# A change to a kernel

A Trainium2 kernel in raw Bass. Each change is traced through the code before it is run; then its result is given, and at the end why.

## The inputs

From the reference program:

~~~python
kernel_name = 'mk_gnn_resnorm_d2_gnn_r32_e8f6f0'
~~~

The reference program's inputs, by name, type and shape:

~~~text
x: float32 [512, 256]
src: int32 [16384]
dst: int32 [16384]
edge_attr_512: float32 [16384, 512]
L0_gnn_m0_w: float32 [512, 256]
L0_gnn_m0_b: float32 [256]
L0_gnn_m1_w: float32 [256, 256]
L0_gnn_m1_b: float32 [256]
L0_gnn_m2_w: float32 [256, 256]
L0_gnn_m2_b: float32 [256]
L0_gnn_d0_w: float32 [256, 1024]
L0_gnn_d0_b: float32 [1024]
L0_gnn_d1_w: float32 [1024, 1024]
L0_gnn_d1_b: float32 [1024]
L0_gnn_d2_w: float32 [1024, 256]
L0_gnn_d2_b: float32 [256]
L0_gnn_ln1_g: float32 [256]
L0_gnn_ln1_b: float32 [256]
L0_gnn_ln2_g: float32 [256]
L0_gnn_ln2_b: float32 [256]
L1_gnn_Wq: float32 [256, 256]
L1_gnn_Wk: float32 [256, 256]
L1_gnn_Wv: float32 [256, 256]
L1_gnn_O_w: float32 [256, 256]
L1_gnn_O_b: float32 [256]
L1_gnn_ln1_w: float32 [256]
L1_gnn_ln1_b: float32 [256]
L1_gnn_f1_w: float32 [256, 512]
L1_gnn_f1_b: float32 [512]
L1_gnn_f2_w: float32 [512, 256]
L1_gnn_f2_b: float32 [256]
L1_gnn_ln2_w: float32 [256]
L1_gnn_ln2_b: float32 [256]
L1_gnn_gru_w_ih: float32 [256, 768]
L1_gnn_gru_w_hh: float32 [256, 768]
L1_gnn_gru_b_ih: float32 [768]
L1_gnn_gru_b_hh: float32 [768]
~~~

## The kernel

This version passes the check below. Parts that the changes do not touch are left out, as marked.

~~~python
from contextlib import ExitStack
import concourse.bass as bass
from concourse import mybir
F32 = mybir.dt.float32
F32R = mybir.dt.float32r
BF16 = mybir.dt.bfloat16
FP16 = mybir.dt.float16
I32 = mybir.dt.int32
ALU = mybir.AluOpType
ACT = mybir.ActivationFunctionType
AX_X = mybir.AxisListType.X
P = 128
N = 512
H = 256
E = 16384
EIN = 512
D = 1024
HEADS = 8
DH = H // HEADS
BLK = 512
TB = BLK // P
NBLK = E // BLK
KE = EIN // P
KH = H // P
KD = D // P
NC = N // P
LN_EPS = 1e-5
WINDOW = 4
PACK_BITS = 12
RSQRT_SEED = 0x5F3759DF - (1 << 22)
COLS = {}
# ... lines 32 to 45 left out
def gnn_kernel(nc, x_rows_d, edges_d, src_d, dst_d, w0_d, w1_d, w2_d, m2b_d, cols_d, rows_d, d0_d, d1_d, d2_d,
               wqk_d, wv_d, wo_d, f1_d, f2_d, wih_d, whh_d, out_d):
    ctx = ExitStack()
    with ctx:
        mem = [ctx]
        def sb(name, shape, dt=F32):
            return mem[0].enter_context(nc.sbuf_tensor(name, shape, dt))
        def sem(name):
            return ctx.enter_context(nc.semaphore(name))
        x_rows = sb("x_rows", [P, NC, H])
        cols = sb("cols", [P, NCOLS])
        d0_w = sb("d0_w", [P, KH, D])
        d1_w = sb("d1_w", [P, KD, D])
        count = sb("count", [P, NC, N])
        ident = sb("ident", [P, P])
# ... lines 61 to 97 left out
        res = sb("res", [P, NC, H])
        hat = sb("hat", [P, NC, H])
        stats = sb("stats", [P, NC, 6])
        mean_var = sb("mean_var", [P, NC, 2])
        half_var = sb("half_var", [P, NC])
        rstd = sb("rstd", [P, NC])
        sq = sb("sq", [P, NC])
        h_rows = sb("h_rows", [P, NC, H])
        skip = sb("skip", [P, NC, H])
# ... lines 107 to 112 stand in the diff
        d0_hi = sb("d0_hi", [P, KD, N], F32R)
        d0_lo = sb("d0_lo", [P, KD, N], F32R)
        d1_hi = sb("d1_hi", [P, KD, N], F32R)
        d1_lo = sb("d1_lo", [P, KD, N], F32R)
        d1w_hi = sb("d1w_hi", [P, 2, KD, P], F32R)
        d1w_lo = sb("d1w_lo", [P, 2, KD, P], F32R)
        d2w_hi = sb("d2w_hi", [P, KD, H], F32R)
        d2w_lo = sb("d2w_lo", [P, KD, H], F32R)
        sum_T = d_T[:, 0:KH]
        d2_w = d0_w[:].rearrange("p k (j n) -> p (k j) n", n=H)
# ... lines 123 to 128 left out
        wo = sb("wo", [P, KH, H])
        f1_w = sb("f1_w", [P, KH, 2 * H])
        f2_w = sb("f2_w", [P, 4, H])
        w_ih = sb("w_ih", [P, KH, 3 * H])
        w_hh = sb("w_hh", [P, KH, 3 * H])
        w_rz = sb("w_rz", [P, KH, 2 * H])
# ... lines 135 to 140 left out
        x1 = sb("x1", [P, NC, H])
        b_rz = sb("b_rz", [P, 2 * H])
        b_n = sb("b_n", [P, 2 * H])
# ... lines 144 to 146 left out
        f1_T = sb("f1_T", [P, 4, N])
        second_mem.close()
        node_mem.close()
        mem[0] = ctx
# ... lines 151 to 156 stand in the diff
            at, _ = COLS[name]
            return cols[:, at + i:at + i + 1]
# ... lines 159 to 164 stand in the diff
        w_loaded, m2b_loaded, idx_loaded = sem("w_loaded"), sem("m2b_loaded"), sem("idx_loaded")
        cols_loaded, early_loaded, rows_loaded = sem("cols_loaded"), sem("early_loaded"), sem("rows_loaded")
        d2_loaded, second_loaded = sem("d2_loaded"), sem("second_loaded")
        iota_ready, iota_cast = sem("iota_ready"), sem("iota_cast")
        ident_zero, ident_ready = sem("ident_zero"), sem("ident_ready")
        w_hi_done, w_split = sem("w_hi_done"), sem("w_split")
        idx_step = sem("idx_step")
        x_hi_done, x_lo_done = sem("x_hi_done"), sem("x_lo_done")
        l0_done, l1_done, l2_done = sem("l0_done"), sem("l1_done"), sem("l2_done")
        gelu0, gelu1, gelu2 = sem("gelu0"), sem("gelu1"), sem("gelu2")
        lo0_done, lo1_done, lo2_done = sem("lo0_done"), sem("lo1_done"), sem("lo2_done")
        m2_biased = sem("m2_biased")
        hot_ready, tile_summed = sem("hot_ready"), sem("tile_summed")
        count_out, count_step = sem("count_out"), sem("count_step")
        sum_scaled, sum_turned = sem("sum_scaled"), sem("sum_turned")
        hat_ready, hat_turned, act_ready = sem("hat_ready"), sem("hat_turned"), sem("act_ready")
        skip_ready = sem("skip_ready")
        d0_done, d1_done, d2_done = sem("d0_done"), sem("d1_done"), sem("d2_done")
        gelu_out, gelu_split = sem("gelu_out"), sem("gelu_split")
        d1w_hi_done, d1w_split = sem("d1w_hi_done"), sem("d1w_split")
        d2w_hi_done, d2w_split = sem("d2w_hi_done"), sem("d2w_split")
        qkv_done, qkv_out = sem("qkv_done"), sem("qkv_out")
        scores_ready, exp_done = sem("scores_ready"), sem("exp_done")
# ... lines 188 to 193 stand in the diff
        out_ready, out_stored = sem("out_ready"), sem("out_stored")
        dve_step = sem("dve_step")
        block = ctx.enter_context(nc.Block())
        def wait(eng, s, value):
# ... lines 198 to 200 left out
        ROUNDS = (NBLK - LEAD - 2) // WINDOW
        class Iteration:
            def __init__(self, b, rnd=None):
                self.b, self.rnd = b, rnd
                self.phase, self.par = b % WINDOW, b % 2
            def count(self, per_block, more=0):
                fixed = per_block * self.b + more
                return fixed if self.rnd is None else self.rnd * (WINDOW * per_block) + fixed
            def windows(self, per_window, more=0):
                fixed = per_window * (self.b // WINDOW) + more
                return fixed if self.rnd is None else self.rnd * per_window + fixed
            def first(self):
                return self.rnd is None and self.b == 0
            def has(self, back=0):
                return self.rnd is not None or 0 <= self.b - back < NBLK
# ... lines 216 to 228 left out
        def _(sp):
            def load_x(b, par, split):
                wait(sp, x_lo_done, split)
                src = edges_d[b] if isinstance(b, int) else edges_d[bass.ds(b, 1)].rearrange("a p n -> p (a n)")
                sp.dma_start(x_raw[:, par].rearrange("p k e -> p (k e)"), src).then_inc(x_loaded[par], 16)
            sp.dma_start(w_raw[:, 0:KE * H], w0_d).then_inc(w_loaded, 16)
            load_x(0, 0, 0)
            sp.dma_start(w_raw[:, KE * H:(KE + KH) * H], w1_d).then_inc(w_loaded, 16)
            sp.dma_start(w_raw[:, (KE + KH) * H:], w2_d).then_inc(w_loaded, 16)
            load_x(1, 1, 0)
            with sp.Fori(0, (NBLK - 2) // 2) as g:
                for par in range(2):
                    load_x(g * 2 + (2 + par), par, g * 4 + (2 + 2 * par))
            sp.wait_ge(tile_summed, E // P)
            sp.wait_ge(count_step, 1 + 8 * (NBLK // WINDOW))
            sp.dma_start(rows[:], rows_d.to_broadcast([P, NROWS])).then_inc(rows_loaded, 16)
            sp.wait_ge(d0_done, KD)
            sp.dma_start(d2_w, d2_d.rearrange("p (a b) -> p a b", b=H)).then_inc(d2_loaded, 16)
            sp.wait_ge(d1_done, KD)
            for dst, src in ((wqk, wqk_d), (wv, wv_d), (w_ih, wih_d), (w_hh, whh_d), (wo, wo_d), (f1_w, f1_d), (f2_w, f2_d)):
                sp.dma_start(dst[:].rearrange("p a b -> p (a b)"), src).then_inc(second_loaded, 16)
            for c in range(NC):
                sp.wait_ge(out_ready, c + 1)
                sp.dma_start(out_d[c], hat[:, c]).then_inc(out_stored, 16)
            sp.wait_ge(out_stored, 16 * NC)
        SECOND = 16 * 7
        @block.gpsimd
        def _(pool):
            pool.iota(iota_i[:], [[1, N]], base=0, channel_multiplier=0).then_inc(iota_ready, 1)
            pool.memset(ident[:], 0.0).then_inc(ident_zero, 1)
# ... lines 259 to 264 stand in the diff
            act.dma_start(dst_i[:], dst_d).then_inc(idx_loaded, 16)
            act.dma_start(cols[:], cols_d).then_inc(cols_loaded, 16)
            act.dma_start(m2b[:].rearrange("p a f -> p (a f)"), m2b_d.to_broadcast([P, 2 * H])).then_inc(m2b_loaded, 16)
            act.dma_start(x_rows[:].rearrange("p c f -> p (c f)"), x_rows_d).then_inc(early_loaded, 16)
            act.dma_start(d0_w[:].rearrange("p a b -> p (a b)"), d0_d).then_inc(early_loaded, 16)
            act.dma_start(d1_w[:].rearrange("p a b -> p (a b)"), d1_d).then_inc(early_loaded, 16)
            act.wait_ge(cols_loaded, 16)
            def edge(it):
                if it.has(1):
                    for h in range(2):
                        act.wait_ge(m2_biased, it.count(2, h - 1))
                        wait(act, lo2_done, it.count(2, h - 3))
                        nc.scalar.activation(m2[:, h], m2_in[:, h], ACT.Gelu)
                        wait(act, tile_summed, it.count(4, 2 * h - 6))
                        nc.scalar.activation(m2_hi[:, h], m2_in[:, h], ACT.Gelu).then_inc(gelu2, 1)
                if it.has():
                    for done, lo_done, read, out, out_hi, bank, bias, signal in (
                            (l0_done, lo0_done, l1_done, m0, m0_hi, bank0(it), "m0_b", gelu0),
                            (l1_done, lo1_done, l2_done, m1, m1_hi, bank1(it), "m1_b", gelu1)):
                        for m in range(KH):
                            act.wait_ge(done, it.count(2, m + 1))
                            wait(act, lo_done, it.count(2, m - 1))
                            nc.scalar.activation(out[:, m], ps[:, bank + m], ACT.Gelu, bias=col(bias, m))
                            wait(act, read, it.count(2, 0))
                            nc.scalar.activation(out_hi[:, m], ps[:, bank + m], ACT.Gelu,
                                                 bias=col(bias, m)).then_inc(signal, 1)
                if it.phase == 0 and it.has(1):
                    act.wait_ge(tile_summed, it.count(4, 0))
                    act.wait_ge(count_step, it.windows(8, -7))
# ... lines 294 to 338 stand in the diff
            act.wait_ge(scores_ready, 1)
            nc.scalar.activation(probs[:], probs[:], ACT.Exp, scale=float(DH) ** -0.5).then_inc(exp_done, 1)
# ... lines 341 to 352 stand in the diff
                if c:
                    act.wait_ge(cand_ready, c)
                    nc.scalar.activation(cand[:, c - 1], cand[:, c - 1], ACT.Tanh).then_inc(cand_tanh, 1)
            act.wait_ge(cand_ready, NC)
            nc.scalar.activation(cand[:, NC - 1], cand[:, NC - 1], ACT.Tanh).then_inc(cand_tanh, 1)
        @block.vector
        def _(dve):
# ... lines 360 to 364 left out
            def rest_x(par, half, hi):
                dve.wait_ge(x_hi_done, hi)
                ks = slice(2 * half, 2 * half + 2)
                nc.vector.tensor_tensor(x_lo[:, par, ks], x_raw[:, par, ks], x_hi[:, par, ks].bitcast(F32),
                                        ALU.subtract).then_inc(x_lo_done, 1)
            nc.vector.memset(count[:], 0.0).then_inc(count_step, 1)
            for n, (lo, hi) in enumerate((W0, W1, W2)):
                dve.wait_ge(w_loaded, 48)
                nc.vector.tensor_copy(w_hi[:, lo:hi], w_raw[:, lo:hi]).then_inc(w_hi_done, 1)
# ... lines 374 to 376 left out
                nc.vector.tensor_tensor(w_lo[:, lo:hi], w_raw[:, lo:hi], w_hi[:, lo:hi].bitcast(F32),
                                        ALU.subtract).then_inc(w_split, 1)
# ... lines 379 to 395 left out
            def hot(it, t):
                wait(dve, tile_summed, it.count(4, t - 7))
                at = bass.ds(it.count(4, t), 1)
# ... lines 399 to 406 left out
            def unpack(it, r):
                dve.wait_ge(count_out, it.windows(2, r - 1))
                dve.wait_ge(count_step, it.windows(8, 4 * r - 7))
                nc.vector.tensor_scalar(part[:, 0], packed[:, r], (1 << PACK_BITS) - 1, None,
                                        ALU.bitwise_and).then_inc(count_step, 1)
                nc.vector.tensor_scalar(part[:, 1], packed[:, r], PACK_BITS, None,
                                        ALU.logical_shift_right).then_inc(count_step, 1)
                for q in range(2):
                    dve.wait_ge(count_step, it.windows(8, 4 * r + q - 6))
                    s = 2 * q + r
                    nc.vector.tensor_tensor(count[:, s], count[:, s], part[:, q], ALU.add).then_inc(count_step, 1)
            def edge(it):
# ... lines 419 to 421 left out
                if it.has(1):
                    for h in range(2):
                        dve.wait_ge(l2_done, it.count(2, h - 1))
                        wait(dve, gelu2, it.count(2, h - 3))
                        nc.vector.tensor_tensor(m2_in[:, h], ps[:, (2 - bank0(it)) + h], m2b[:].rearrange("p a f -> p (a f)"),
                                                ALU.add).then_inc(m2_biased, 1)
# ... lines 428 to 438 left out
                if counted:
                    unpack(it, 0)
                if it.has():
                    rest(it, 0, gelu0, m0, m0_hi, m0_lo, lo0_done)
                    if more:
                        rest_x(nxt, 1, it.count(1, 2))
# ... lines 445 to 447 left out
                    hot(it, 2)
                    rest(it, 0, gelu1, m1, m1_hi, m1_lo, lo1_done)
                    hot(it, 3)
                    rest(it, 1, gelu1, m1, m1_hi, m1_lo, lo1_done)
# ... lines 452 to 520 stand in the diff
                    dve.wait_ge(d2w_hi_done, m - 2)
# ... lines 522 to 540 stand in the diff
            SPLIT = NC - 1
            def score_products(c):
                dve.wait_ge(qkv_out, 2 * c + 2)
                if c >= 2:
                    dve.wait_ge(prod_summed, c - 1)
                q = qk_rows[:, c, 0:H].rearrange("p (h a d) -> p h a d", h=HEADS, a=1).to_broadcast(pairs)
                k = qk_rows[:, c, H:2 * H].rearrange("p (a g d) -> p a g d", a=1, g=HEADS).to_broadcast(pairs)
                view = prod[:, c % 2].rearrange("p (d h g) -> p h g d", h=HEADS, g=HEADS)
                ins = nc.vector.tensor_tensor(view, q, k, ALU.mult)
                if c < SPLIT:
                    ins.then_inc(prod_ready, 1)
                else:
                    link(ins)
            def score_sums(c):
                dve.wait_ge(prod_summed, c + 1)
                part_sums = ps[:, SUMS[c % 2], 0:H].rearrange("p (d r) -> p r d", d=4)
                nc.vector.tensor_reduce(probs[:, c].rearrange("p h g -> p (h g)"), part_sums, AX_X,
                                        ALU.add).then_inc(score_read, 1)
# ... lines 559 to 572 left out
            nc.vector.tensor_tensor(flat, flat, each_g(top), ALU.subtract).then_inc(scores_ready, 1)
# ... lines 574 to 576 left out
            link(nc.vector.tensor_tensor(flat, flat, each_g(total), ALU.mult))
            for c in range(SPLIT):
                dve.wait_ge(prod_summed, max(SPLIT, SPLIT + c - 1))
                sm = probs[:, c].rearrange("p h (g a) -> p g h a", a=1).to_broadcast(pairs)
                v = v_rows[:, c].rearrange("p (g a d) -> p g a d", a=1, g=HEADS).to_broadcast(pairs)
                nc.vector.tensor_tensor(prod[:, c % 2].rearrange("p (g h d) -> p g h d", h=HEADS, g=HEADS), sm, v,
                                        ALU.mult).then_inc(prod_ready, 1)
            dve.wait_ge(prod_summed, SPLIT + 2)
            sm = probs[:, 3].rearrange("p h (a g) -> p h a g", a=1).to_broadcast([P, HEADS, DH, HEADS])
            v = v_rows[:, 3].rearrange("p (a g d) -> p a d g", a=1, g=HEADS).to_broadcast([P, HEADS, DH, HEADS])
            view = prod[:, 1].rearrange("p (h d g) -> p h d g", h=HEADS, d=DH)
            link(nc.vector.tensor_tensor(view, sm, v, ALU.mult))
            nc.vector.tensor_reduce(x1[:, 3].rearrange("p (h d) -> p h d", h=HEADS), view, AX_X,
# ... lines 590 to 611 stand in the diff
                dve.wait_ge(gn_ready, c + 1)
                dve.wait_ge(rz_sig, c + 1)
                link(nc.vector.tensor_tensor(gn[:, c, H:2 * H], gn[:, c, H:2 * H], rz[:, c, 0:H], ALU.mult))
                nc.vector.tensor_tensor(cand[:, c], gn[:, c, 0:H], gn[:, c, H:2 * H], ALU.add).then_inc(cand_ready, 1)
            def gru_out(c):
                dve.wait_ge(cand_tanh, c + 1)
                nc.vector.tensor_tensor(gn[:, c, 0:H], xp[:, c], cand[:, c], ALU.add)
                link(nc.vector.tensor_tensor(res[:, c], h_rows[:, c], cand[:, c], ALU.subtract))
                link(nc.vector.tensor_tensor(res[:, c], res[:, c], rz[:, c, H:2 * H], ALU.mult))
# ... lines 621 to 626 stand in the diff
                if 1 <= i < NC + 1:
# ... lines 628 to 637 stand in the diff
                at = ((0, KE, KE + KH)[n] + k) * H
                return part[:, at + m * P:at + (m + 1) * P]
            def passes(a_hi, a_lo, b_hi, b_lo):
                return (a_hi, b_hi), (a_hi, b_lo), (a_lo, b_hi)
            def layer(it, n, bank, hi, lo, chunks, free, free_count, in_ready, in_count, done):
                for m in range(KH):
                    wait(pe, free, it.count(*free_count(m)))
                    for k in range(chunks):
# ... lines 646 to 648 left out
                        ops = passes(w(n, k, m, w_hi), w(n, k, m, w_lo), hi[:, k], lo[:, k])
                        for i, (a, b) in enumerate(ops):
                            last = nc.tensor.matmul(ps[:, bank + m], a, b, start=(k == 0 and i == 0),
                                                    stop=(k == chunks - 1 and i == 2))
                    last.then_inc(done, 1)
            def sum_tile(it, t):
                par = 1 - it.par
                pe.wait_ge(hot_ready, it.count(4, t - 3))
                pe.wait_ge(lo2_done, it.count(2, t // 2 - 1))
# ... lines 658 to 660 left out
                if phase == 0 and t == 0 and not first:
                    pe.wait_ge(count_out, it.windows(2, 0))
                half, at = t // 2, (t % 2) * H
# ... lines 664 to 667 left out
                for r in range(2):
                    last = nc.tensor.matmul(ps[:, CNT + r], pack_hot[:, par, t, r * P:(r + 1) * P], dst_hot[:, par, t],
                                            start=(phase == 0 and t == 0), stop=(phase == WINDOW - 1 and t == TB - 1),
                                            skip_group_check=True)
                last.then_inc(tile_summed, 1)
            def messages(it):
                for t in range(TB):
                    h = t // 2
                    if t % 2 == 0:
                        pe.wait_ge(gelu0, it.count(2, h + 1))
                    if t == 0:
                        pe.wait_ge(lo1_done, it.count(2, 2))
                    out = ps[:, bank0(it) + h, (t % 2) * H:(t % 2 + 1) * H]
                    for k in range(KH):
                        e = slice(t * P, (t + 1) * P)
                        at = (KE + KH + k) * H
                        ops = passes(m1_hi[:, k, e], m1_lo[:, k, e], w_hi[:, at:at + H], w_lo[:, at:at + H])
                        for i, (a, b) in enumerate(ops):
                            last = nc.tensor.matmul(out, a, b, start=(k == 0 and i == 0), stop=(k == KH - 1 and i == 2))
                    if t % 2:
                        last.then_inc(l2_done, 1)
            def edge(it):
# ... lines 690 to 697 left out
                if it.has():
                    if it.first():
                        pe.wait_ge(w_split, 3)
                    layer(it, 1, bank1(it), m0_hi, m0_lo, KH, m2_biased, lambda m: (2, m - 1),
                          lambda k: [(lo0_done, it.count(2, k + 1))], None, l1_done)
# ... lines 703 to 706 left out
                    messages(it)
            iterations(pe, edge)
            def turn(src, k, c, out):
                return nc.tensor.transpose(out, src, ident[:])
# ... lines 711 to 754 stand in the diff
                                                stop=(k == KD - 1 and i == 2))
                last.then_inc(d1_done, 1)
            pe.wait_ge(d2w_split, 2)
# ... lines 758 to 773 stand in the diff
                    for k in range(KH):
                        last = nc.tensor.matmul(ps[:, bank, 0:width], act_T[:, k, c * P:(c + 1) * P], weights[:, k],
                                                start=(k == 0), stop=(k == KH - 1))
                last.then_inc(qkv_done, 1)
            for i in range(2 * (NC - 1)):
# ... lines 779 to 784 left out
                for j in range(HEADS):
                    last = nc.tensor.matmul(ps[:, SUMS[i % 2], 0:H], ident[:], prod[:, c % 2, j * H:(j + 1) * H],
                                            start=(j == 0), stop=(j == HEADS - 1))
                last.then_inc(prod_summed, 1)
            pe.wait_ge(count_step, 1 + 8 * (NBLK // WINDOW))
            for s in range(NC):
                if s < NC - 1:
                    pe.wait_ge(x1_out, s + 1)
# ... lines 793 to 815 stand in the diff
                for at, wn in ((0, w_ih), (H, w_hh)):
                    for k in range(KH):
                        last = nc.tensor.matmul(ps[:, bank + 1, at:at + H], act_T[:, k, c * P:(c + 1) * P],
                                                wn[:, k, 2 * H:3 * H], start=(k == 0), stop=(k == KH - 1))
                last.then_inc(gru_done, 1)
def kernel(**inputs):
# ... lines 822 to 825 left out
    def chunked(w):
        return np.ascontiguousarray(w.reshape(-1, P, w.shape[1]).transpose(1, 0, 2).reshape(P, -1))
# ... lines 828 to 856 left out
~~~

## The check

Each version is built for the chip and then run in the instruction-level simulator with its race detector on. The run must end, and the outputs must be finite and agree with the reference within bounds. A version can fail by a data race, a semaphore race, a deadlock, NaN or inf, wrong values, a read of memory that it has not written, or a refusal by the build. The simulator fills memory that was never written with NaN and refuses most reads of bytes that still belong to an earlier tile.

## Change 1, to the kernel above

~~~diff
--- before.py
+++ after.py
@@ -107,6 +107,7 @@
         skip2 = sb("skip2", [P, NC, H])
         xp = sb("xp", [P, NC, H])
         act_T = sb("act_T", [P, KH, N])
+        bias_sum = sb("bias_sum", [P, 2, H])
         node_mlp_mem = ExitStack()
         mem[0] = node_mlp_mem
         d_T = sb("d_T", [P, 4, N])
@@ -151,6 +152,10 @@
         ps = ctx.enter_context(nc.psum_tensor("ps", [P, 8, 512], F32))
         SUM, CNT = 4, 6
         SUMS = (2, 3)
+        GRU_BANKS = (0, 4, 6, 0)
+        CHUNKS = (range(0, NC // 2), range(NC // 2, NC))
+        NH = N // 2
+        HALF = (slice(0, NH), slice(NH, N))
         def rows4(bank):
             return ps[:, bank:bank + NC, 0:H]
         def col(name, i):
@@ -159,6 +164,16 @@
         def row(name, lo=0, n=None):
             at, size = ROWS[name]
             return rows[:, at + lo:at + lo + (n or size)]
+        def product_rows(c):
+            return ps[:, 4 + c, 0:H]
+        def sum_rows(c):
+            return ps[:, (0, 1, CNT, CNT + 1)[c], 0:H]
+        def turned_bank(half, k):
+            return ps[:, 2 + half, k * NH:(k + 1) * NH]
+        def row_half(r):
+            return r.rearrange("p (a f) -> p a f", a=1).to_broadcast([P, NC // 2, H])
+        def bias_row(i):
+            return bias_sum[:, i]
         def row_all(name):
             return row(name).rearrange("p (a f) -> p a f", a=1).to_broadcast([P, NC, H])
         x_loaded = [sem("x_loaded0"), sem("x_loaded1")]
@@ -188,6 +203,7 @@
         prod_ready, prod_summed, score_read = sem("prod_ready"), sem("prod_summed"), sem("score_read")
         x1_out, x1_ready, gathered = sem("x1_out"), sem("x1_ready"), sem("gathered")
         rz_weights = sem("rz_weights")
+        bias_sums = sem("bias_sums")
         o_done, f1_done, f1_relu, f2_done = sem("o_done"), sem("f1_done"), sem("f1_relu"), sem("f2_done")
         gru_done, rz_ready, rz_sig = sem("gru_done"), sem("rz_ready"), sem("rz_sig")
         gn_ready, cand_ready, cand_tanh = sem("gn_ready"), sem("cand_ready"), sem("cand_tanh")
@@ -259,6 +275,14 @@
             pool.wait_ge(ident_zero, 1)
             pool.affine_select(out=ident[:], in_=ident[:], compare_op=ALU.not_equal, fill=1.0, base=0,
                                pattern=[[-1, P]], channel_multiplier=1).then_inc(ident_ready, 1)
+            pool.wait_ge(rows_loaded, 16)
+            for i, (norm_bias, bias) in enumerate((("ln1_b", "d2_b"), ("t_ln1_b", "f2_b"))):
+                pool.tensor_tensor(bias_sum[:, i], row(norm_bias), row(bias), ALU.add).then_inc(bias_sums, 2)
+            pool.wait_ge(second_loaded, SECOND)
+            pool.tensor_tensor(w_rz[:], w_ih[:, :, 0:2 * H], w_hh[:, :, 0:2 * H], ALU.add).then_inc(rz_weights, 1)
+            pool.tensor_tensor(b_rz[:], row("b_ih", 0, 2 * H), row("b_hh", 0, 2 * H), ALU.add).then_inc(bias_sums, 1)
+            pool.tensor_copy(b_n[:, 0:H], row("b_ih", 2 * H, H)).then_inc(bias_sums, 1)
+            pool.tensor_copy(b_n[:, H:2 * H], row("b_hh", 2 * H, H)).then_inc(bias_sums, 1)
         @block.scalar
         def _(act):
             act.dma_start(src_i[:], src_d).then_inc(idx_loaded, 16)
@@ -294,45 +318,48 @@
                     for r in range(2):
                         nc.scalar.activation(packed[:, r], ps[:, CNT + r], ACT.Copy).then_inc(count_out, 1)
             iterations(act, edge)
-            for m in range(KH):
-                nc.scalar.activation(sum_T[:, m], ps[:, SUM + m], ACT.Copy, scale=1.0 / 30.0).then_inc(sum_scaled, 1)
             turned = [0]
-            def affine(scale=None, bias=None):
+            def affine(half, scale=None, bias=None):
                 turned[0] += 1
                 act.wait_ge(hat_turned, turned[0])
                 for k in range(KH):
+                    out, src = act_T[:, k, HALF[half]], turned_bank(half, k)
                     if scale:
-                        nc.scalar.activation(act_T[:, k], ps[:, 2 + k], ACT.Identity, bias=col(bias, k),
+                        nc.scalar.activation(out, src, ACT.Identity, bias=col(bias, k),
                                              scale=col(scale, k)).then_inc(act_ready, 1)
                     else:
-                        nc.scalar.activation(act_T[:, k], ps[:, 2 + k], ACT.Copy).then_inc(act_ready, 1)
+                        nc.scalar.activation(out, src, ACT.Copy).then_inc(act_ready, 1)
             def round_d1w(m):
                 if m >= 2:
                     act.wait_ge(d1_done, m - 1)
                 nc.scalar.activation(d1w_hi[:, m % 2], d1_w[:, :, m * P:(m + 1) * P], ACT.Copy).then_inc(d1w_hi_done, 1)
-            def gelu_split_out(i, bank, bias, hi):
+            def gelu_split_out(i, out, bias, hi):
                 if i >= 4:
                     act.wait_ge(gelu_split, i - 3)
-                nc.scalar.activation(d_T[:, i % 4], ps[:, bank], ACT.Gelu, bias=bias)
-                nc.scalar.activation(hi, ps[:, bank], ACT.Gelu, bias=bias).then_inc(gelu_out, 1)
+                nc.scalar.activation(d_T[:, i % 4, 0:hi.shape[-1]], out, ACT.Gelu, bias=bias)
+                nc.scalar.activation(hi, out, ACT.Gelu, bias=bias).then_inc(gelu_out, 1)
             act.wait_ge(early_loaded, 48)
             round_d1w(0)
             round_d1w(1)
-            affine("ln1_g", "ln1_b")
-            for m in range(KD):
-                act.wait_ge(d0_done, m + 1)
-                gelu_split_out(m, 4 + m % 4, col("d0_b", m), d0_hi[:, m])
+            affine(0, "ln1_g", "ln1_b")
+            for i in range(2 * KD):
+                half, m = divmod(i, KD)
+                if i == 2:
+                    affine(1, "ln1_g", "ln1_b")
+                act.wait_ge(d0_done, i + 1)
+                gelu_split_out(i, ps[:, 4 + m % 4, 0:NH], col("d0_b", m), d0_hi[:, m, HALF[half]])
             for m in range(KD):
                 act.wait_ge(d1_done, m + 1)
-                gelu_split_out(KD + m, m % 4, col("d1_b", m), d1_hi[:, m])
+                gelu_split_out(2 * KD + m, ps[:, m % 4], col("d1_b", m), d1_hi[:, m])
                 if m + 2 < KD:
                     round_d1w(m + 2)
                 if m in (3, 4):
                     act.wait_ge(d2_loaded, 16)
                     ks = slice((m - 3) * 4, (m - 3) * 4 + 4)
                     nc.scalar.activation(d2w_hi[:, ks], d2_w[:, ks], ACT.Copy).then_inc(d2w_hi_done, 1)
-            affine()
             for c in range(NC):
+                if c % 2 == 0:
+                    affine(c // 2)
                 act.wait_ge(qkv_done, c + 1)
                 nc.scalar.activation(qk_rows[:, c], ps[:, c % 2], ACT.Copy).then_inc(qkv_out, 1)
                 nc.scalar.activation(v_rows[:, c], ps[:, 4 + c % 2, 0:H], ACT.Copy).then_inc(qkv_out, 1)
@@ -341,12 +368,17 @@
             for i in range(NC - 1):
                 act.wait_ge(prod_summed, NC + i)
                 nc.scalar.activation(x1[:, i], ps[:, SUMS[(i + 1) % 2], 0:H], ACT.Copy).then_inc(x1_out, 1)
-            affine()
-            affine("t_ln1_w", "t_ln1_b")
-            for m in range(4):
-                act.wait_ge(f1_done, m + 1)
-                nc.scalar.activation(f1_T[:, m], ps[:, 4 + m], ACT.Relu, bias=col("f1_b", m)).then_inc(f1_relu, 1)
-            affine("t_ln2_w", "t_ln2_b")
+            for half in range(2):
+                affine(half)
+            for half in range(2):
+                affine(half, "t_ln1_w", "t_ln1_b")
+                for pair in range(2):
+                    act.wait_ge(f1_done, 2 * half + pair + 1)
+                    for m in (2 * pair, 2 * pair + 1):
+                        nc.scalar.activation(f1_T[:, m, HALF[half]], ps[:, pair, (m % 2) * NH:(m % 2 + 1) * NH], ACT.Relu,
+                                             bias=col("f1_b", m)).then_inc(f1_relu, 1)
+            for half in range(2):
+                affine(half, "t_ln2_w", "t_ln2_b")
             for c in range(NC):
                 act.wait_ge(rz_ready, c + 1)
                 nc.scalar.activation(rz[:, c], rz[:, c], ACT.Sigmoid).then_inc(rz_sig, 1)
@@ -452,69 +484,85 @@
                 if counted:
                     unpack(it, 1)
             iterations(dve, edge)
-            for r in range(2):
-                unpack(Iteration(NBLK), r)
             steps = [0]
-            def link(ins):
+            def step(ins):
                 steps[0] += 1
                 ins.then_inc(dve_step, 1)
-                dve.wait_ge(dve_step, steps[0])
-            def root(cs):
-                link(nc.vector.tensor_scalar(half_var[:, cs], mean_var[:, cs, 1], LN_EPS, 0.5, ALU.add, ALU.mult))
-                link(nc.vector.tensor_scalar(sq[:, cs].bitcast(I32), half_var[:, cs].bitcast(I32), 1, None,
-                                             ALU.logical_shift_right))
-                link(nc.vector.tensor_scalar(rstd[:, cs].bitcast(I32), sq[:, cs].bitcast(I32), -1.0, float(RSQRT_SEED),
-                                             ALU.mult, ALU.add))
-                for _ in range(3):
-                    link(nc.vector.tensor_tensor(sq[:, cs], rstd[:, cs], rstd[:, cs], ALU.mult))
-                    link(nc.vector.tensor_tensor(sq[:, cs], sq[:, cs], half_var[:, cs], ALU.mult))
-                    link(nc.vector.scalar_tensor_tensor(rstd[:, cs], sq[:, cs], 1.5, rstd[:, cs], ALU.subtract, ALU.mult,
-                                                        reverse0=True))
+                return steps[0]
+            def link(ins):
+                dve.wait_ge(dve_step, step(ins))
             def moments(chunks):
+                cs = slice(chunks[0], chunks[-1] + 1)
                 for c in chunks:
                     ins = nc.vector.bn_aggr(mean_var[:, c], stats[:, c])
                 link(ins)
-                root(slice(chunks[0], chunks[-1] + 1))
+                link(nc.vector.tensor_scalar(half_var[:, cs], mean_var[:, cs, 1], LN_EPS, 0.5, ALU.add, ALU.mult))
+                link(nc.vector.tensor_scalar(rstd[:, cs].bitcast(I32), half_var[:, cs].bitcast(I32), -0.5,
+                                             float(RSQRT_SEED), ALU.mult, ALU.add))
+                for _ in range(3):
+                    for c in chunks:
+                        one = slice(c, c + 1)
+                        ins = nc.vector.scalar_tensor_tensor(sq[:, one], rstd[:, one], half_var[:, one], rstd[:, one],
+                                                             ALU.mult, ALU.mult)
+                    link(ins)
+                    link(nc.vector.scalar_tensor_tensor(rstd[:, cs], sq[:, cs], 1.5, rstd[:, cs], ALU.subtract, ALU.mult,
+                                                        reverse0=True))
             def normed(src, out, c):
                 return nc.vector.tensor_scalar(out[:, c], src[:, c], mean_var[:, c, 0:1], rstd[:, c:c + 1],
                                                ALU.subtract, ALU.mult)
-            def norm(done, product, add):
-                for c in range(NC):
+            def sums_and_stats(chunks, done, product, add):
+                written = []
+                for c in chunks:
                     dve.wait_ge(done, c + 1)
-                    link(nc.vector.tensor_tensor(res[:, c], product[:, c], add[:, c], ALU.add))
+                    written.append(step(nc.vector.tensor_tensor(res[:, c], product(c), add[:, c], ALU.add)))
+                for c, at in zip(chunks, written):
+                    dve.wait_ge(dve_step, at)
                     ins = nc.vector.bn_stats(stats[:, c], res[:, c])
                 link(ins)
-                moments(range(NC))
-                for c in range(NC):
-                    normed(res, hat, c).then_inc(hat_ready, 1)
-                hats[0] += NC
-            def rows_after(weight, bias, add):
-                dve.wait_ge(hat_ready, hats[0])
-                link(nc.vector.tensor_tensor(h_rows[:], hat[:], row_all(weight), ALU.mult))
-                link(nc.vector.tensor_tensor(h_rows[:], h_rows[:], row_all(bias), ALU.add))
-                if add:
-                    link(nc.vector.tensor_tensor(skip[:], h_rows[:], row_all(add), ALU.add))
+            def norm(half, done, product, add):
+                sums_and_stats(CHUNKS[half], done, product, add)
+                moments(CHUNKS[half])
+                hats_written(half, lambda c: normed(res, hat, c))
             hats = [0]
+            def hats_written(half, one):
+                for c in CHUNKS[half]:
+                    one(c).then_inc(hat_ready, 1)
+                hats[0] += len(CHUNKS[half])
+            def rows_after(half, weight, bias, add, hat_count):
+                dve.wait_ge(hat_ready, hat_count)
+                cs = slice(2 * half, 2 * half + 2)
+                out = skip if add else h_rows
+                link(nc.vector.tensor_tensor(out[:, cs], hat[:, cs], row_half(row(weight)), ALU.mult))
+                nc.vector.tensor_tensor(out[:, cs], out[:, cs], row_half(add if add else row(bias)), ALU.add).then_inc(skip_ready, 1)
+                skips[0] += 1
+            skips = [0]
             def rest_d1w(m):
                 dve.wait_ge(d1w_hi_done, m + 1)
                 nc.vector.tensor_tensor(d1w_lo[:, m % 2], d1_w[:, :, m * P:(m + 1) * P], d1w_hi[:, m % 2].bitcast(F32),
                                         ALU.subtract).then_inc(d1w_split, 1)
-            def rest_gelu(i, hi, lo):
+            def rest_gelu(i, n, hi, lo):
                 dve.wait_ge(gelu_out, i + 1)
-                nc.vector.tensor_tensor(lo, d_T[:, i % 4], hi.bitcast(F32), ALU.subtract).then_inc(gelu_split, 1)
+                nc.vector.tensor_tensor(lo, d_T[:, i % 4, 0:n], hi.bitcast(F32), ALU.subtract).then_inc(gelu_split, 1)
+            dve.wait_ge(tile_summed, E // P)
+            for m in range(KH):
+                nc.vector.tensor_scalar(sum_T[:, m], ps[:, SUM + m], 1.0 / 30.0, None, ALU.mult).then_inc(sum_scaled, 1)
             dve.wait_ge(early_loaded, 48)
-            norm(sum_turned, rows4(0), x_rows)
+            for half in range(2):
+                norm(half, sum_turned, sum_rows, x_rows)
             rest_d1w(0)
+            rest_d1w(1)
+            for r in range(2):
+                unpack(Iteration(NBLK), r)
+            for i in range(2 * KD):
+                half, m = divmod(i, KD)
+                rest_gelu(i, NH, d0_hi[:, m, HALF[half]], d0_lo[:, m, HALF[half]])
             dve.wait_ge(rows_loaded, 16)
-            rows_after("ln1_g", "ln1_b", "d2_b")
+            dve.wait_ge(bias_sums, 4)
+            rows_after(0, "ln1_g", None, bias_row(0), hats[0])
+            rows_after(1, "ln1_g", None, bias_row(0), hats[0])
+            link(nc.vector.tensor_tensor(skip2[:], x_rows[:], row_all("ln2_b"), ALU.add))
             for m in range(KD):
-                rest_gelu(m, d0_hi[:, m], d0_lo[:, m])
-                if m == 0:
-                    rest_d1w(1)
-                if m == 1:
-                    link(nc.vector.tensor_tensor(skip2[:], x_rows[:], row_all("ln2_b"), ALU.add))
-            for m in range(KD):
-                rest_gelu(KD + m, d1_hi[:, m], d1_lo[:, m])
+                rest_gelu(2 * KD + m, N, d1_hi[:, m], d1_lo[:, m])
                 if m + 2 < KD:
                     rest_d1w(m + 2)
                 if m in (3, 4):
@@ -522,19 +570,27 @@
                     ks = slice((m - 3) * 4, (m - 3) * 4 + 4)
                     nc.vector.tensor_tensor(d2w_lo[:, ks], d2_w[:, ks], d2w_hi[:, ks].bitcast(F32),
                                             ALU.subtract).then_inc(d2w_split, 1)
-            for c in range(NC):
-                one = slice(c, c + 1)
-                dve.wait_ge(d2_done, c + 1)
-                link(nc.vector.tensor_tensor(res[:, c], rows4(4)[:, c], skip[:, c], ALU.add))
-                link(nc.vector.bn_stats(stats[:, c], res[:, c]))
-                moments([c])
-                link(nc.vector.scalar_tensor_tensor(res[:, c], res[:, c], mean_var[:, c, 0:1], row("ln2_g"),
-                                                    ALU.subtract, ALU.mult))
-                link(nc.vector.scalar_tensor_tensor(res[:, c], res[:, c], rstd[:, one], skip2[:, c], ALU.mult, ALU.add))
-                link(nc.vector.bn_stats(stats[:, c], res[:, c]))
-                moments([c])
-                normed(res, xp, c).then_inc(hat_ready, 1)
-            hats[0] += NC
+            dve.wait_ge(skip_ready, skips[0])
+            def between_norms(chunks):
+                marks = [step(nc.vector.scalar_tensor_tensor(res[:, c], res[:, c], mean_var[:, c, 0:1], row("ln2_g"),
+                                                             ALU.subtract, ALU.mult)) for c in chunks]
+                for i, c in enumerate(chunks):
+                    dve.wait_ge(dve_step, marks[i])
+                    marks[i] = step(nc.vector.scalar_tensor_tensor(res[:, c], res[:, c], rstd[:, c:c + 1], skip2[:, c],
+                                                                   ALU.mult, ALU.add))
+                for i, c in enumerate(chunks):
+                    dve.wait_ge(dve_step, marks[i])
+                    ins = nc.vector.bn_stats(stats[:, c], res[:, c])
+                link(ins)
+            sums_and_stats(CHUNKS[0], d2_done, product_rows, skip)
+            moments(CHUNKS[0])
+            between_norms(CHUNKS[0])
+            sums_and_stats(CHUNKS[1], d2_done, product_rows, skip)
+            moments(range(NC))
+            hats_written(0, lambda c: normed(res, xp, c))
+            between_norms(CHUNKS[1])
+            moments(CHUNKS[1])
+            hats_written(1, lambda c: normed(res, xp, c))
             dve.wait_ge(hat_ready, hats[0])
             link(nc.vector.tensor_tensor(skip[:], xp[:], row_all("O_b"), ALU.add))
             pairs = [P, HEADS, HEADS, DH]
@@ -590,22 +646,21 @@
                                     ALU.add).then_inc(x1_ready, 1)
             dve.wait_ge(x1_ready, 1)
             dve.wait_ge(x1_out, SPLIT)
-            for c in range(NC):
-                dve.wait_ge(gathered, 1)
-                nc.vector.tensor_tensor(hat[:, c], x1[:, c], rows4(4)[:, c], ALU.mult).then_inc(hat_ready, 1)
-            hats[0] += NC
-            dve.wait_ge(second_loaded, SECOND)
-            nc.vector.tensor_tensor(w_rz[:], w_ih[:, :, 0:2 * H], w_hh[:, :, 0:2 * H], ALU.add).then_inc(rz_weights, 1)
-            nc.vector.tensor_tensor(b_rz[:], row("b_ih", 0, 2 * H), row("b_hh", 0, 2 * H), ALU.add)
-            nc.vector.tensor_copy(b_n[:, 0:H], row("b_ih", 2 * H, H))
-            link(nc.vector.tensor_copy(b_n[:, H:2 * H], row("b_hh", 2 * H, H)))
-            norm(o_done, rows4(4), skip)
-            rows_after("t_ln1_w", "t_ln1_b", "f2_b")
-            norm(f2_done, rows4(0), skip)
-            rows_after("t_ln2_w", "t_ln2_b", None)
+            for half in range(2):
+                dve.wait_ge(gathered, half + 1)
+                hats_written(half, lambda c: nc.vector.tensor_tensor(hat[:, c], x1[:, c], product_rows(c), ALU.mult))
+            for half in range(2):
+                norm(half, o_done, product_rows, skip)
+                rows_after(half, "t_ln1_w", None, bias_row(1), hats[0])
+            for half in range(2):
+                dve.wait_ge(skip_ready, skips[0])
+                norm(half, f2_done, product_rows, skip)
+                rows_after(half, "t_ln2_w", "t_ln2_b", None, hats[0])
+            dve.wait_ge(skip_ready, skips[0])
+            dve.wait_ge(bias_sums, 7)
             def gates_in(c):
                 dve.wait_ge(gru_done, c + 1)
-                bank = 2 * (c % 2)
+                bank = GRU_BANKS[c]
                 nc.vector.tensor_tensor(rz[:, c], ps[:, bank], b_rz[:], ALU.add).then_inc(rz_ready, 1)
                 nc.vector.tensor_tensor(gn[:, c], ps[:, bank + 1], b_n[:], ALU.add).then_inc(gn_ready, 1)
             def candidate_in(c):
@@ -621,6 +676,11 @@
                 link(nc.vector.tensor_tensor(res[:, c], res[:, c], gn[:, c, 0:H], ALU.add))
                 nc.vector.bn_stats(stats[:, c], res[:, c]).then_inc(dve_step, 1)
                 steps[0] += 1
+            def last_norm(half):
+                dve.wait_ge(dve_step, steps[0])
+                moments(CHUNKS[half])
+                for c in CHUNKS[half]:
+                    normed(res, hat, c).then_inc(out_ready, 1)
             for i in range(NC + 2):
                 if i < NC:
                     gates_in(i)
@@ -628,10 +688,9 @@
                     candidate_in(i - 1)
                 if i >= 2:
                     gru_out(i - 2)
-            dve.wait_ge(dve_step, steps[0])
-            moments(range(NC))
-            for c in range(NC):
-                normed(res, hat, c).then_inc(out_ready, 1)
+                if i == 3:
+                    last_norm(0)
+            last_norm(1)
         @block.tensor
         def _(pe):
             def w(n, k, m, part):
@@ -711,44 +770,52 @@
             pe.wait_ge(sum_scaled, 2)
             pe.wait_ge(ident_ready, 1)
             for c in range(NC):
+                if c == NC // 2:
+                    pe.wait_ge(count_out, 2 * (NBLK // WINDOW))
                 for m in range(KH):
-                    last = nc.tensor.transpose(rows4(0)[:, c, m * P:(m + 1) * P], sum_T[:, m, c * P:(c + 1) * P], ident[:])
+                    last = nc.tensor.transpose(sum_rows(c)[:, m * P:(m + 1) * P], sum_T[:, m, c * P:(c + 1) * P], ident[:])
                 last.then_inc(sum_turned, 1)
             hats = [0]
             acts = [0]
-            def turn_rows(src):
-                for c in range(NC):
+            def turn_rows(src, half):
+                for i, c in enumerate(CHUNKS[half]):
                     hats[0] += 1
                     pe.wait_ge(hat_ready, hats[0])
                     for k in range(KH):
-                        last = nc.tensor.transpose(ps[:, 2 + k, c * P:(c + 1) * P], src[:, c, k * P:(k + 1) * P], ident[:])
+                        last = nc.tensor.transpose(turned_bank(half, k)[:, i * P:(i + 1) * P], src[:, c, k * P:(k + 1) * P],
+                                                   ident[:])
                 last.then_inc(hat_turned, 1)
                 acts[0] += KH
-                pe.wait_ge(act_ready, acts[0])
-            def to_columns(weights, chunks, m, rhs, bank):
+                return acts[0]
+            def to_columns(weights, chunks, m, rhs, half, out):
                 for k in range(chunks):
-                    last = nc.tensor.matmul(ps[:, bank], weights[:, k, m * P:(m + 1) * P], rhs[:, k], start=(k == 0),
+                    last = nc.tensor.matmul(out, weights[:, k, m * P:(m + 1) * P], rhs[:, k, HALF[half]], start=(k == 0),
                                             stop=(k == chunks - 1))
                 return last
-            def to_rows(lhs, chunks, weights, bank, done):
-                for c in range(NC):
+            def to_rows(lhs, chunks, weights, half, done):
+                for c in CHUNKS[half]:
                     for k in range(chunks):
-                        last = nc.tensor.matmul(rows4(bank)[:, c], lhs[:, k, c * P:(c + 1) * P], weights[:, k],
+                        last = nc.tensor.matmul(product_rows(c), lhs[:, k, c * P:(c + 1) * P], weights[:, k],
                                                 start=(k == 0), stop=(k == chunks - 1))
                     last.then_inc(done, 1)
-            turn_rows(hat)
             pe.wait_ge(early_loaded, 48)
+            turned = [turn_rows(hat, 0), None]
+            for i in range(2 * KD):
+                half, m = divmod(i, KD)
+                if i == 2:
+                    turned[1] = turn_rows(hat, 1)
+                if m == 0:
+                    pe.wait_ge(act_ready, turned[half])
+                if i >= 4:
+                    pe.wait_ge(gelu_out, i - 3)
+                to_columns(d0_w, KH, m, act_T, half, ps[:, 4 + m % 4, 0:NH]).then_inc(d0_done, 1)
             for m in range(KD):
                 if m >= 4:
-                    pe.wait_ge(gelu_out, m - 3)
-                to_columns(d0_w, KH, m, act_T, 4 + m % 4).then_inc(d0_done, 1)
-            for m in range(KD):
-                if m >= 4:
-                    pe.wait_ge(gelu_out, KD + m - 3)
+                    pe.wait_ge(gelu_out, 2 * KD + m - 3)
                 pe.wait_ge(d1w_split, m + 1)
                 for k in range(KD):
                     if m == 0:
-                        pe.wait_ge(gelu_split, k + 1)
+                        pe.wait_ge(gelu_split, KD + k + 1)
                     ops = passes(d1w_hi[:, m % 2, k], d1w_lo[:, m % 2, k], d0_hi[:, k], d0_lo[:, k])
                     for i, (a, b) in enumerate(ops):
                         last = nc.tensor.matmul(ps[:, m % 4], a, b, start=(k == 0 and i == 0),
@@ -758,16 +825,17 @@
             for c in range(NC):
                 for k in range(KD):
                     if c == 0:
-                        pe.wait_ge(gelu_split, KD + k + 1)
+                        pe.wait_ge(gelu_split, 2 * KD + k + 1)
                     e = slice(c * P, (c + 1) * P)
                     ops = passes(d1_hi[:, k, e], d1_lo[:, k, e], d2w_hi[:, k], d2w_lo[:, k])
                     for i, (a, b) in enumerate(ops):
-                        last = nc.tensor.matmul(rows4(4)[:, c], a, b, start=(k == 0 and i == 0),
+                        last = nc.tensor.matmul(product_rows(c), a, b, start=(k == 0 and i == 0),
                                                 stop=(k == KD - 1 and i == 2))
                 last.then_inc(d2_done, 1)
-            turn_rows(xp)
-            pe.wait_ge(second_loaded, SECOND)
             for c in range(NC):
+                if c % 2 == 0:
+                    pe.wait_ge(act_ready, turn_rows(xp, c // 2))
+                    pe.wait_ge(second_loaded, SECOND)
                 if c >= 2:
                     pe.wait_ge(qkv_out, 2 * c - 2)
                 for bank, weights, width in ((c % 2, wqk, 2 * H), (4 + c % 2, wv, H)):
@@ -793,23 +861,35 @@
                 else:
                     pe.wait_ge(x1_ready, 1)
                 for c in range(NC):
-                    last = nc.tensor.matmul(rows4(4)[:, c], count[:, s, c * P:(c + 1) * P], x1[:, s], start=(s == 0),
+                    last = nc.tensor.matmul(product_rows(c), count[:, s, c * P:(c + 1) * P], x1[:, s], start=(s == 0),
                                             stop=(s == NC - 1))
-            last.then_inc(gathered, 1)
-            turn_rows(hat)
-            to_rows(act_T, KH, wo, 4, o_done)
-            turn_rows(hat)
-            for m in range(4):
-                to_columns(f1_w, KH, m, act_T, 4 + m).then_inc(f1_done, 1)
-            pe.wait_ge(f1_relu, 4)
-            to_rows(f1_T, 4, f2_w, 0, f2_done)
-            turn_rows(hat)
+                    if s == NC - 1 and c % 2:
+                        last.then_inc(gathered, 1)
+            for half in range(2):
+                pe.wait_ge(act_ready, turn_rows(hat, half))
+                to_rows(act_T, KH, wo, half, o_done)
+            for half in range(2):
+                pe.wait_ge(act_ready, turn_rows(hat, half))
+                for pair in range(2):
+                    for m in (2 * pair, 2 * pair + 1):
+                        last = to_columns(f1_w, KH, m, act_T, half, ps[:, pair, (m % 2) * NH:(m % 2 + 1) * NH])
+                    last.then_inc(f1_done, 1)
+                for c in CHUNKS[half]:
+                    for k in range(4):
+                        if c == CHUNKS[half][0]:
+                            pe.wait_ge(f1_relu, 4 * half + k + 1)
+                        last = nc.tensor.matmul(product_rows(c), f1_T[:, k, c * P:(c + 1) * P], f2_w[:, k],
+                                                start=(k == 0), stop=(k == 3))
+                    last.then_inc(f2_done, 1)
             pe.wait_ge(rz_weights, 1)
             for c in range(NC):
-                if c >= 2:
-                    pe.wait_ge(rz_ready, c - 1)
-                    pe.wait_ge(gn_ready, c - 1)
-                bank = 2 * (c % 2)
+                if c % 2 == 0:
+                    pe.wait_ge(act_ready, turn_rows(hat, c // 2))
+                if GRU_BANKS[c] in GRU_BANKS[:c]:
+                    before = GRU_BANKS.index(GRU_BANKS[c])
+                    pe.wait_ge(rz_ready, before + 1)
+                    pe.wait_ge(gn_ready, before + 1)
+                bank = GRU_BANKS[c]
                 for k in range(KH):
                     nc.tensor.matmul(ps[:, bank], act_T[:, k, c * P:(c + 1) * P], w_rz[:, k], start=(k == 0),
                                      stop=(k == KH - 1))
~~~

### Trace

1. The diff in order.
- Adds `bias_sum` [P,2,H], 2 KiB per partition, in the node region before `d_T`.
- Adds `GRU_BANKS`, `CHUNKS`, `HALF` and bank helpers: products in banks 4..7, sum rows in 0, 1, 6, 7, turned halves in 2 and 3.
- Adds the `bias_sums` semaphore.
- Pool gains the bias sums, `w_rz`, `b_rz` and `b_n`.
- ACT: the sum scaling leaves, `affine` goes by half, and gelu runs over 2*KD half-width items.
- DVE: takes the sum scaling, a new rsqrt start, half norms, `unpack` after the first norms, `rest_gelu` over 2*KD items, and regrouped later norms.
- PE: half-wise turns, `d0` in 16 half-width groups, the `gelu_split` offsets, then half-wise f1, f2 and GRU.
- The `sync` block has no hunk.

2. Sum path. DVE waits `tile_summed >= 128`, then reads banks 4 and 5 into `sum_T` with `sum_scaled` reaching 2. PE waits for 2. Chunks 0 and 1 go to banks 0 and 1. At c=2 PE waits `count_out >= 2*8 = 16`, which is when ACT has copied both count banks out, and only then writes banks 6 and 7. That wait closes the count-bank question.

3. Do the `d0` matmuls reach bank 6 while DVE still reads sum rows there? i=0 and i=1 write banks 4 and 5, which DVE read before `sum_scaled`. At i=2 the code first runs `turned[1] = turn_rows(hat, 1)`, which waits `hat_ready` 3 and 4. DVE writes those hats after its `sum_rows` reads of banks 6 and 7. The bank 6 write follows on PE, so it is ordered.

4. Bank and slot reuse among the 16 items. PE waits `gelu_out >= i-3`. For i=8 (half 1, m=0, bank 4) the previous user is i=4, and the wait is for 5, the count after i=4. For i=15 the wait is for 12, the count after i=11. `d_T[:, i % 4]` on ACT is protected by `gelu_split >= i-3` in the same way. The alias `sum_T = d_T[:, 0:KH]` is overwritten after `d0_done >= 1`. MATMULs complete in program order by the Trainium skill's TensorE page, so the earlier transposes out of `sum_T` are finished by then.

5. Is there a cycle with `unpack` moved later? DVE does both norms, `rest_d1w(0)` and `rest_d1w(1)`, then `unpack`. The `d1w_hi` roundings come before `affine` on ACT, `count_out` is already given, and ACT's gelu for i=0..3 needs no `gelu_split`. DVE reaches `rest_gelu(0)`, and all proceed.

6. Who else consumes `d0_done`? Its total was KD = 8. PE now runs `for i in range(2 * KD):` with `.then_inc(d0_done, 1)`, so the total is 16. ACT was changed to `act.wait_ge(d0_done, i + 1)`. The printed sync block still holds:
`sp.wait_ge(d0_done, KD)`
`sp.dma_start(d2_w, d2_d.rearrange("p (a b) -> p a b", b=H)).then_inc(d2_loaded, 16)`
The value 8 used to mean that every first-layer group was done. Now it is met after i=7, the end of half 0.

7. What does that DMA overwrite? `d2_w = d0_w[:].rearrange("p k (j n) -> p (k j) n", n=H)` names the same bytes as `d0_w`, all 2*1024*4 = 8 KiB per partition. PE at i=8..15 still executes `to_columns(d0_w, KH, m, act_T, half, ...)`, reading `weights[:, k, m * P:(m + 1) * P]` for m=0..7 and k=0,1. That is again the whole of `d0_w`.

8. Could an earlier wait on SP hold the DMA past i=15? SP first waits `tile_summed` 128 and `count_step >= 1 + 8*8 = 65`. The latter is reached when DVE ends the two `unpack` calls, before `rest_gelu(0)`. SP then issues the rows DMA without waiting for it. PE at i=15 needs `gelu_out >= 12`. ACT's item 11 needs `gelu_split >= 8`, which DVE gives only after `unpack`. So 65 is reached before the half-1 work can end, and neither wait covers i=8..15. The DMA's only remaining gate is 8.

9. Does anything make PE wait for the DMA, or the reverse? PE waits `gelu_out` and `act_ready` in that loop. `d2_loaded` is waited for by ACT and DVE only around m=3 of the next layer. SP's next gate, `d1_done`, stands after the DMA. The DMA write and the eight half-1 groups' reads have no order between them. At i=8, `d0_done` is 8 and SP is free to go, while PE has eight gelu-paced groups ahead.

10. `d1_done` still totals 8, with SP waiting for 8, so that consumer is sound. `gelu_split` in `d1`: for k=0 PE waits 9, the count after i=8, which is half 1, m=0; for k=7 it waits 16. Both halves of `d0_hi[:, k]` are then split. In `d2`, k=0 waits 17. These counts agree.

11. Pool operands are all SBUF. `bias_sums` goes 2, 4, 5, 6, 7 against waits for 4 and 7. Pool starts `w_rz` after `second_loaded >= 112`, whose DMAs follow `d1_done >= 8`. Whether `w_rz`, `b_rz` and `b_n` lie clear of `d1_hi` and `d1_lo` depends on allocation lines left out, so nothing is concluded. The same holds for `res` and `d1w_lo` against `packed` and `part`, now that `unpack` comes later.

12. Rsqrt start: -0.5 times the bits plus the seed stands for the shift and negate. Float32 rounding moves the start by a few tens of bit units, and three Newton steps absorb it.

13. Late banks. PE reuses f1 banks 0 and 1 for half 1 after `f1_relu >= 4`. GRU banks 4 and 5 follow `turn_rows(hat, 0)`, after DVE's reads of product rows 0 and 1. Banks 6 and 7 follow the half-1 turn. Bank 0 at c=3 waits `rz_ready` and `gn_ready >= 1`. All are ordered.

14. Weighing. The stale threshold in the sync block leaves the load of `d2_w` unordered with the second half's reads of `d0_w`. This holds on every schedule, since no semaphore joins them, and the race detector should meet it in the node MLP, before any output comparison. Wrong values would be the consequence behind it. The forecast is a data race on the bytes of `d0_w`.

Verdict before the run: it fails with a data race (chance of passing: 4 in 100).

### Result

The version failed with a data race.

~~~text
RaceCondition: Single-core race (core 0)
READ(d0_w) without proper synchronization with prior op WRITE(d0_w) that updates d2_loaded to 16, but this READ only waited on d2_loaded >= 0. The prior op is SDMA packets on HWDGE queue of SP (qSPDynamicHW) engines 0,1,2,3,4,5,6,7,8,9,10,11,12,13,14,15 (#36 on engine 0).
Prior Instruction I-92 :  SP DMACopy wait:S[d0_done]>=8 out=[dt.float32@d0_w_set:[[2048, 128], [1, 2048]]] in=[dt.float32@in_d2_dram_set:[[2048, 128], [1, 2048]]] queue=qSPDynamicHW mode=Copy oob_is_err=True cce_op=AluOpType.bypass single_packet=False ant_dge_precooked=True  update:S[d2_loaded]+=16
Current Instruction I-2781 :  PE Matmult wait:S[gelu_out]>=5 out=[dt.float32@ps_set+2048:[[4096, 128], [1, 256]]] in=[dt.float32@act_T_set+256:[[1024, 128], [1, 256]], dt.float32@d0_w_set:[[2048, 128], [1, 128]]] start_tensor_calc=True stop_tensor_calc=False tile_size=(128, 128) tile_position=(0, 0) 
~~~

## Trying a fix

Steps 6 to 9 found this. I-92 is the `d2_w` load, released by `d0_done`>=8; I-2781 is item i=8, with `gelu_out`>=5, `act_T_set+256` and bank 4 at `ps_set+2048`, touching `d0_w`. The load must wait for all 16 groups.

~~~diff
--- before.py
+++ after.py
@@ -259,5 +259,5 @@
             sp.wait_ge(count_step, 1 + 8 * (NBLK // WINDOW))
             sp.dma_start(rows[:], rows_d.to_broadcast([P, NROWS])).then_inc(rows_loaded, 16)
-            sp.wait_ge(d0_done, KD)
+            sp.wait_ge(d0_done, 2 * KD)
             sp.dma_start(d2_w, d2_d.rearrange("p (a b) -> p a b", b=H)).then_inc(d2_loaded, 16)
             sp.wait_ge(d1_done, KD)
~~~

The sixteenth increment follows the last matmul that reads `d0_w`, so the load is ordered after both halves. No cycle arises: items 0 to 15 need nothing from this load, and `d2_loaded` is first awaited in the next layer. The other printed counts agree. The remaining risk is placement in left-out lines: Pool now writes `w_rz`, `b_rz` and `b_n` while `d2` may still run, and the later `unpack` may meet aliased bytes. Chance of passing: 86 in 100.

The patched version passed the check.

The pass confirms that no race remains on `d0_w` and that the wait for 16 closes no cycle. It also bears out, for the checker, the placements and the later `unpack` that the forecast left open; the patched version was not run on a chip. The patch cures the fault. It gives up only the overlap of the `d2_w` load with the half-1 groups, which was the race itself. The printed code shows no other place to mend.

## Why change 1 failed

The code decides the case: where a wait alone keeps a write behind its readers, it must not be met before the last reader's increment. In the passing kernel PE raised `d0_done` once for each of `KD` full-width groups, so `sp.wait_ge(d0_done, KD)` was met only when the last read of `d0_w` had completed.

A chip is exposed to the same race, because by the Trainium skill's architecture page engines synchronize only through semaphores. The second-half products could use `d2` weights (not run).

The trace in hindsight. The forecast was right, and for the real cause. Steps 6 and 7 decided it, and step 8 rightly excluded the `count_step` wait. Step 9 is false in one detail: only ACT waits on `d2_loaded`. At m=3 and m=4 DVE waits on `d2w_hi_done`, which ACT raises after that wait. The conclusion of step 9 stands, since PE waits on neither before the half-1 groups.

The patched version differs from the failing one only in that threshold and passes. For the checker this settles the doubt step 11 left on left-out allocation lines (`w_rz`, `b_rz`, `b_n`, and the later `unpack` against `res` and `d1w_lo`), and it settles the rsqrt start that step 12 argued by estimate.

To carry over. When a loop is split so that a semaphore is incremented more often, recompute every wait on that semaphore on every engine, including blocks the diff does not touch. Look first at waits that release a DMA into an aliased buffer such as `d2_w` over `d0_w`.
